# A change to a kernel

A Trainium2 kernel in raw Bass. Each change is traced through the code before it is run; then its result is given, and at the end why.

## The inputs

From the reference program:

~~~python
kernel_name = 'mk_conv_seq_d1_conv_nhwc768_a81cee'
_drawn_inputs = setup_inputs
def setup_inputs(seed: int = 0):
    np.random.seed(seed)
    _w = jnp.asarray
    def _rec_inputs():
        import jax
        import jax.numpy as jnp
        _gk = jax.random.key(seed)
        x = -4.65e-05 + 0.9999 * jax.random.normal(jax.random.fold_in(_gk, 1), (4, 128, 128, 768), jnp.float32)
        return x
    x = _rec_inputs()
    def _L0_conv_setup():
        import jax, jax.numpy as jnp
        import numpy as np
        B, H, W, C = (4, 128, 128, 768)
        NUM_BLOCKS = 8
        BLOCK = C // NUM_BLOCKS
        HSF = 1
        SCALE = 0.02
        LAMBD = 0.01
        HARD_FRAC = 1.0
        def softshrink(v, lambd):
            return jnp.where(v > lambd, v - lambd, jnp.where(v < -lambd, v + lambd, 0.0))
        key = jax.random.key(seed)
        ks = jax.random.split(key, 5)
        return {'x': jax.random.normal(ks[0], (B, H, W, C), dtype=jnp.float32), 'w1': SCALE * jax.random.normal(ks[1], (2, NUM_BLOCKS, BLOCK, BLOCK * HSF), dtype=jnp.float32), 'b1': SCALE * jax.random.normal(ks[2], (2, NUM_BLOCKS, BLOCK * HSF), dtype=jnp.float32), 'w2': SCALE * jax.random.normal(ks[3], (2, NUM_BLOCKS, BLOCK * HSF, BLOCK), dtype=jnp.float32), 'b2': SCALE * jax.random.normal(ks[4], (2, NUM_BLOCKS, BLOCK), dtype=jnp.float32)}
    _L0_conv_all = _L0_conv_setup()
    _L0_conv_in = {k: v for k, v in _L0_conv_all.items() if k in ('w1', 'b1', 'w2', 'b2', )}
    del _L0_conv_all
    return {
        "x": x,
        "L0_conv_w1": _L0_conv_in["w1"],
        "L0_conv_b1": _L0_conv_in["b1"],
        "L0_conv_w2": _L0_conv_in["w2"],
        "L0_conv_b2": _L0_conv_in["b2"],
    }
def setup_inputs(seed=0):
    import zlib
    import numpy as np
    out = dict(_drawn_inputs(seed))
    spreads = {}
    factors = {'L0_conv_b1': 8.0}
    for name, (base, spread) in spreads.items():
        noise = np.random.default_rng([zlib.crc32(name.encode()), seed]).standard_normal(out[name].shape)
        drawn = base * np.exp(spread * noise) if base else spread * noise
        out[name] = jnp.asarray(drawn.astype(out[name].dtype))
    for name, factor in factors.items():
        out[name] = (out[name] * factor).astype(out[name].dtype)
    return out
~~~

## The kernel

This version passes the check below. Parts that the changes do not touch are left out, as marked.

~~~python
from contextlib import ExitStack
import concourse.bass as bass
from concourse import mybir
ACT = mybir.ActivationFunctionType
ALU = mybir.AluOpType
F32 = mybir.dt.float32
F32R = mybir.dt.float32r
B, H, W, C = 4, 128, 128, 768
NB = 8
CB = C // NB
LAMBD = 0.01
HC = H // 2 + 1
HS = H // 2 - 1
HALF = 64
KW = W // 2 + 1
PAIRS = 2
STEPS = B * NB // PAIRS
BIG = 128
SMALL = 2 * CB - BIG
CUT = BIG - CB
CG = 4
LINE_SIZES = [CG] * 22 + [3, 2, 2, 1]
LINE_GROUPS = [(sum(LINE_SIZES[:i]), n) for i, n in enumerate(LINE_SIZES)]
NG = len(LINE_GROUPS)
assert sum(LINE_SIZES) == CB and NG % 2 == 0
RING = 5
# ... lines 27 to 42 stand in the diff
NU = len(GROUP_PAIRS)
EDGES = 1
PARTS = [(u, h) for u in range(NU) for h in range(-(-len(GROUP_PAIRS[u]) // 2))]
NP = len(PARTS)
LATE = 12
FOLD_ROWS = 10
FOLDS = -(-HALF // FOLD_ROWS)
# ... lines 50 to 55 stand in the diff
PIECES = HALF // LOAD_ROWS
STORES = 2 * len(STORE_AFTER)
COLS = {}
_at = 0
for _name, _n in (("fwd_w", W), ("fwd_w_odd", W), ("fwd_h", H), ("inv_h", H), ("inv_w_even", W), ("inv_w_odd", W),
                  ("merge_even", H), ("merge_odd", H)):
    COLS[_name] = (_at, _at + _n)
    _at += _n
TABLE = _at
FWD = 2 * W
MIX = {}
_at = 0
for _name, _n in (("w1_small_small", 2 * SMALL), ("w1_big", 2 * CB), ("w2_big", 2 * CB), ("w1_small_big", BIG),
                  ("w2_small", 2 * CB), ("b1", 2), ("b2", 2 * CB)):
    MIX[_name] = (_at, _at + _n)
    _at += _n
MIXED = _at
# ... lines 73 to 116 left out
def mixing_layout(w1, b1, w2, b2):
    import numpy as np
    w1, b1, w2, b2 = (np.asarray(a, dtype=np.float32) for a in (w1, b1, w2, b2))
    out = np.zeros((NB, 128, MIXED), np.float32)
    def part(name):
        a, b = MIX[name]
        return out[:, :, a:b]
    for name, w in (("w1_big", w1), ("w2_big", w2)):
# ... lines 125 to 127 left out
    for lo in (0, SMALL):
        rows = slice(lo, lo + SMALL)
        o = part("w1_small_big")
        o[:, rows, 0:CB], o[:, rows, CB:] = w1[1][:, CUT:], w1[0][:, CUT:, 0:CUT]
        o = part("w2_small")
        o[:, rows, 0:CB], o[:, rows, CB:] = w2[1][:, CUT:], w2[0][:, CUT:]
        part("w1_small_small")[:, rows, rows] = w1[0][:, CUT:, CUT:]
        part("b1")[:, rows, 1] = b1[1][:, CUT:]
# ... lines 136 to 138 left out
def build(nc, x, mix, table, out):
    with ExitStack() as ctx:
        def sb(name, shape, dt=F32):
# ... lines 142 to 168 stand in the diff
        cleared = sem("cleared")
        x_loaded = [[sem(f"x_loaded{p}_{i}") for i in range(PIECES)] for p in range(PAIRS)]
# ... lines 171 to 180 left out
        line_done = sem("line_done")
        line_act = sem("line_act")
        line_dve = sem("line_dve")
# ... lines 184 to 202 left out
        shrunk = sem("shrunk")
        merge_done = sem("merge_done")
# ... lines 205 to 227 stand in the diff
        Z_BANK, BIG_BANK, SMALL_BANK, OUT_BANK = 0, 1, 3, 4
        E_BANK = OUT_BANK + 1
        ROW0_BANK = 4
        def line_bank(stage, g):
            return (g + ROW0_BANK + 1) % 8 if stage == 0 else g % 8
        def row_bank(g):
# ... lines 234 to 249 stand in the diff
            c, n = LINE_GROUPS[g]
            return ring[g % RING][:, 0:n, 0:127], xs[p][:, 1:128, c:c + n].rearrange("p h c -> p c h")
        def pack_moves(g, a=0, b=128):
            c, n = LINE_GROUPS[g]
            return ring[g % RING][:, 0:n, a:b], ydg[:, a:b, c:c + n].rearrange("p k c -> p c k")
        def spectrum(kw):
            if kw in (0, KW - 1):
                return yedge, (0 if kw == 0 else 2)
            return ydg, 2 * kw
        def evens(u):
            return [a for a, _ in GROUP_PAIRS[u]]
        def odds(u):
            return [b for _, b in GROUP_PAIRS[u] if b is not None]
# ... lines 263 to 276 left out
        def out_banks(u, h):
            bank = OUT_BANK + 2 * out_set(u, h)
            return slice(bank, bank + 2)
        def set_before(u, h):
            return max([part_at(*o) for o in PARTS[:part_at(u, h) - 1] if out_set(*o) == out_set(u, h)], default=0)
        def small_rows(u):
            return BIG if odds(u) else SMALL
        def odd_rows(g):
            return max(HG * g, 1), min(HG * g + HG, H // 2)
        def mirror(t, a, b):
            return t[:, H - a:H - b:-1, :]
        with nc.Block() as block:
            @block.sync
            def _(sp):
                sp.dma_start(tab[:, 0:FWD], table[:, 0:FWD]).then_inc(fwd_loaded, 16)
                def load_x(n, b, p):
                    src = x[bass.ds(b, 1), :, :, bass.ds(n * CB, CB)].rearrange("o h w c -> (o w) h c")
                    for i in range(PIECES):
                        a, e = i * LOAD_ROWS, (i + 1) * LOAD_ROWS
                        for lo, hi in ((a, e + (e == HALF)), (H + 1 - e, H + 1 - max(a, 1))):
                            sp.dma_start(xs[p][:, lo:hi, :], src[:, lo:hi, :]).then_inc(x_loaded[p][i], 16)
                def load_weights(n):
                    sp.dma_start(wts[:], mix[bass.ds(n, 1)].rearrange("o p c -> (o p) c")).then_inc(weights_loaded, 16)
                load_x(0, 0, 0)
                sp.dma_start(tab[:, FWD:TABLE], table[:, FWD:TABLE]).then_inc(table_loaded, 16)
                load_weights(0)
                load_x(0, 1, 1)
                def step(t, last):
                    for p in range(PAIRS):
                        q = t * PAIRS + p
                        if p == PAIRS - 1 and not last:
                            sp.wait_ge(shrunk, NP * q + NP)
                            load_weights((q + 1) // B)
                        b = q % B
                        dst = out[bass.ds(b, 1), :, :, bass.ds(q // B * CB, CB)].rearrange("o h w c -> (o w) h c")
# ... lines 312 to 318 stand in the diff
                            a = e
                        sp.wait_ge(stored[p], (t + 1) * 16 * STORES)
                        if not last:
                            load_x((q + PAIRS) // B, (q + PAIRS) % B, p)
                with sp.Fori(0, STEPS - 1) as t:
                    step(t, False)
                step(STEPS - 1, True)
            @block.tensor
# ... lines 327 to 332 stand in the diff
                    for g in range(NG):
                        bank = line_bank(0, g)
# ... lines 335 to 341 stand in the diff
                        pe.wait_ge(line_pack_sems[who], PACKED_A[who] * q + upto(packer_a, g, who))
                        for j in range(LINE_GROUPS[g][1]):
                            o = ps[:, bank, j * 128:(j + 1) * 128]
                            slot = ring[g % RING][:, j, :]
                            pe.matmul(o[0:HALF], slot[:, 0:HALF], mat("fwd_w"), start=True, stop=True)
                            mm = pe.matmul(o[HALF:127], slot[:, HALF:127], mat("fwd_w_odd"), start=True, stop=True)
                        mm.then_inc(line_done, 1)
# ... lines 349 to 355 stand in the diff
                            pe.wait_ge(tail_packed, RING * q + g + 1)
                        for j in range(LINE_GROUPS[g][1]):
# ... lines 358 to 366 stand in the diff
                    if h == 0 and u in (1, 2):
                        pe.wait_ge(zbig_ready, NP * q + part_at(u - 1, 0))
# ... lines 369 to 373 left out
                    for k, kw in enumerate([a for a, _ in pairs] + [b for _, b in pairs if b is not None]):
                        t, s = spectrum(kw)
                        mm = pe.matmul(ps[:, z_bank(u, h), k * H:(k + 1) * H],
                                       t[:, s:s + 2, :].rearrange("p k c -> p (k c)")[:, 0:BIG], mat("fwd_h"),
                                       start=True, stop=True)
                    mm.then_inc(zbig_done, 1)
                def fwd_small(q, u):
                    if u > 1:
                        pe.wait_ge(zbig_ready, NP * q + last_part(u))
                    for k, pair in enumerate(GROUP_PAIRS[u]):
                        for i, kw in enumerate(pair):
                            if kw is not None:
                                t, s = spectrum(kw)
                                mm = pe.matmul(ps[i * SMALL:(i + 1) * SMALL, z_bank(u, "small"), k * H:(k + 1) * H],
                                               t[:, s + 1, CUT:CB], mat("fwd_h"), start=True, stop=True)
                    mm.then_inc(zsmall_done, 1)
                def mix1_whole(q, u):
# ... lines 391 to 394 left out
                    n = len(evens(u)) * H
                    for i in range(halves(u)):
                        cols = slice(i * n, (i + 1) * n)
                        o = ps[:, BIG_BANK + i, 0:n]
                        pe.matmul(o, w1_parts(w1lo)[1], zhi[:, cols], start=True, stop=False)
# ... lines 400 to 404 left out
                    for i in range(halves(u)):
                        cols = slice(i * n, (i + 1) * n)
                        mm = pe.matmul(ps[:, BIG_BANK + i, 0:n], w1_parts(w1hi)[1], zlo[:, cols], start=False, stop=False)
                    mm.then_inc(split_read, 1)
                    r = small_rows(u)
                    o = ps[0:r, SMALL_BANK, 0:n]
                    hi, lo = (w1_parts(w)[0][0:r, 0:r] for w in (w1hi, w1lo))
# ... lines 412 to 415 left out
                def mix1_columns(q, u):
                    n = len(evens(u)) * H
                    for i in range(halves(u)):
                        mm = pe.matmul(ps[i * SMALL:(i + 1) * SMALL, SMALL_BANK, 0:n],
                                       mix_part("w1_big")[:, BIG:2 * CB], zbig[u % 2][:, i * n:(i + 1) * n],
                                       start=False, stop=True)
                    mm.then_inc(small_mixed, 1)
                def mix1_rows(q, u):
                    n = len(evens(u)) * H
                    hi, lo = w1_parts(w1hi)[2], w1_parts(w1lo)[2]
                    zh, zl = zsmall_hi[u % 2], zsmall_lo[u % 2]
                    for w, z, stop in ((lo, zh, False), (hi, zh, False), (hi, zl, True)):
                        for i in range(halves(u)):
                            half = slice(i * SMALL, (i + 1) * SMALL)
                            mm = pe.matmul(ps[:, BIG_BANK + i, 0:n], w[half], z[half, 0:n], start=False, stop=stop)
                    mm.then_inc(big_mixed, 1)
                def mix2_outputs(u, h):
                    for k in range(len(part_pairs(u, h))):
                        for i in range(halves(u)):
                            yield (ps[:, out_banks(u, h).start + i, k * 2 * CB:(k + 1) * 2 * CB], 2 * h + k, i, k == 0)
                def mix2_whole(q, u):
                    pe.wait_ge(hbig_ready, NU * q + u + 1)
                    n = len(evens(u))
                    for h in range(-(-n // 2)):
                        if set_before(u, h):
                            pe.wait_ge(bias_done, NP * q + set_before(u, h))
                        for o, pair, i, first in mix2_outputs(u, h):
                            k = i * n + pair
                            mm = pe.matmul(o, hbig[:, k * H:(k + 1) * H], mix_part("w2_big"),
                                           start=first, stop=False, skip_group_check=True)
                    mm.then_inc(hbig_read, 1)
                def mix2_rows(q, u):
                    pe.wait_ge(hsmall_ready, NU * q + u + 1)
                    for h in range(-(-len(evens(u)) // 2)):
                        for o, pair, i, _ in mix2_outputs(u, h):
                            half = slice(i * SMALL, (i + 1) * SMALL)
                            mm = pe.matmul(o, hsmall[half, pair * H:(pair + 1) * H], mix_part("w2_small")[half],
                                           start=False, stop=True, skip_group_check=True)
                        mm.then_inc(mix2_done, 1)
                def merge(q):
                    pe.wait_ge(shrunk, NP * q + part_at(EDGES, 0))
                    pe.wait_ge(bias_done, NP * q + part_at(NU - 3, 0))
                    o = ps[:, E_BANK, 0:2 * CB].rearrange("p (k c) -> p k c", k=2)
                    pe.matmul(o, mat("merge_even"), edge[:, :, 0:CB], start=True, stop=False)
                    pe.matmul(o, mat("merge_odd"), edge[:, :, CB:2 * CB], start=False, stop=True).then_inc(merge_done, 1)
                def keep_warm(q, n):
# ... lines 462 to 490 stand in the diff
                    for p in range(PAIRS):
# ... lines 492 to 498 stand in the diff
                            if it == 1 and p == 0:
                                pe.wait_ge(signs_set, t + 1)
# ... lines 501 to 524 left out
                        inverse_lines(q)
                        first_rows(q)
                        for g in range(1, NF):
                            rows(q, g)
            @block.scalar
            def _(act):
                def pack_lines(q, p, g):
                    if g >= RING:
                        act.wait_ge(line_done, lines_before(q, 0, g - RING) + 1)
                    act.copy(*line_pack_moves(p, g)).then_inc(line_packed_act, 1)
# ... lines 535 to 551 stand in the diff
                    act.wait_ge(row0_copied, q + 1)
                    act.dma_start(ydg[127:128, :, :], row0[:]).then_inc(row0_moved, 16)
                    act.dma_start(yedge[127:128, 0:4:2, :],
                                  row0[0:2]).then_inc(row0_moved, 16)
                def early_pack(q, g):
                    act.wait_ge(shrunk, NP * q + last_part(NU - 3))
# ... lines 558 to 563 stand in the diff
                    dst = zbig[u % 2][:, 0:m * n].rearrange("p (i n) -> p i n", i=m)[:, :, 2 * h * H:2 * h * H + k]
                    act.copy(dst, ps[:, z_bank(u, h), 0:m * k].rearrange("p (i n) -> p i n", i=m)).then_inc(zbig_ready, 1)
                def round_big(q, u):
# ... lines 567 to 569 left out
                    n = halves(u) * len(evens(u)) * H
                    act.copy(zhi[:, 0:n], zbig[u % 2][:, 0:n]).then_inc(zhi_ready, 1)
                def round_small(q, u):
# ... lines 573 to 575 left out
                    n, r = len(GROUP_PAIRS[u]) * H, small_rows(u)
                    act.copy(zsmall_hi[u % 2][0:r, 0:n],
                             ps[0:r, z_bank(u, "small"), 0:n]).then_inc(zsmall_hi_ready, 1)
                def relu(q, u):
                    n, r, m = len(evens(u)) * H, small_rows(u), halves(u)
# ... lines 581 to 584 left out
                    act.activation(hbig[:, 0:m * n].rearrange("p (i n) -> p i n", i=m),
                                   ps[:, BIG_BANK:BIG_BANK + m, 0:n], ACT.Relu, bias=b1[:, 0:1]).then_inc(hbig_ready, 1)
# ... lines 587 to 589 left out
                    act.activation(hsmall[0:r, 0:n], ps[0:r, SMALL_BANK, 0:n], ACT.Relu,
                                   bias=b1[0:r, 1:2]).then_inc(hsmall_ready, 1)
                def step(t, last):
# ... lines 593 to 599 stand in the diff
                            w = wts[CB:BIG, a:b].rearrange("p (i c) -> p i c", i=2)[:, :, 0:CB]
                            act.mul(w, w, -1.0)
                            a = MIX["w1_small_big"][0]
                            w = wts[:, a:a + 2 * BIG].rearrange("p (i c) -> p i c", i=2)[:, :, 0:CB]
# ... lines 604 to 610 stand in the diff
                                for h in range(2):
                                    if (it, h) in PARTS:
# ... lines 613 to 621 left out
                        act.copy(ydg[:, 0:2, :].rearrange("p k c -> p (k c)"),
                                 ps[:, E_BANK, 0:2 * CB]).then_inc(merged, 1)
                        for g in range(2, RING):
# ... lines 625 to 631 stand in the diff
                            for g in range(RING):
                                pack_lines(q + 1, 1 - p, g)
                act.wait_ge(cleared, 1)
# ... lines 635 to 640 stand in the diff
            @block.vector
            def _(dve):
                def fold(q, p, i):
                    a, b = fold_rows(i)
                    xp, xm = xs[p][:, a:b, :], mirror(xs[p], a, b)
                    if i == FOLDS - 1:
                        edges = xs[p][:, 0:HALF + 1:HALF, :]
                        dve.tensor_tensor(edges, edges, edges, ALU.add)
                    dve.tensor_tensor(xp, xp, xm, ALU.add).then_inc(pair_sums, 1)
                    dve.wait_ge(pair_sums, FOLDS * q + i + 1)
                    dve.scalar_tensor_tensor(xm, xm, -2.0, xp, ALU.mult, ALU.add).then_inc(pairs_folded, 1)
                def pack_lines(q, p, g):
                    dve.wait_ge(line_done, lines_before(q, 0, g - RING) + 1)
                    dve.tensor_copy(*line_pack_moves(p, g)).then_inc(line_packed_dve, 1)
# ... lines 655 to 682 stand in the diff
                    n = halves(u) * len(evens(u)) * H
                    dve.tensor_tensor(zlo[:, 0:n], zbig[u % 2][:, 0:n], zhi[:, 0:n], ALU.subtract).then_inc(zlo_ready, 1)
                    n, r = len(GROUP_PAIRS[u]) * H, small_rows(u)
                    dve.wait_ge(zsmall_hi_ready, NU * q + u + 1)
                    dve.tensor_tensor(zsmall_lo[u % 2][0:r, 0:n], ps[0:r, z_bank(u, "small"), 0:n],
                                      zsmall_hi[u % 2][0:r, 0:n], ALU.subtract).then_inc(zsmall_ready, 1)
                def shrink(q, u, h):
                    pairs, m = part_pairs(u, h), halves(u)
                    ne, at = len(pairs), part_at(u, h)
                    n = m * ne * 2 * CB
                    v, c = biased[at % 2][:, 0:n], clamped[:, 0:n]
                    def parts(t):
                        return t.rearrange("p (i k c) -> p i k c", i=m, c=2 * CB)
                    d = ps[:, out_banks(u, h), 0:ne * 2 * CB][:, 0:m].rearrange("p i (k c) -> p i k c", c=2 * CB)
                    b2 = mix_part("b2").rearrange("p (i k c) -> p i k c", i=1, k=1).broadcast_to([128, m, ne, 2 * CB])
                    dve.wait_ge(mix2_done, NP * q + at)
# ... lines 699 to 705 stand in the diff
                    dve.wait_ge(clamp_done, NP * q + at)
                    first = 0
                    if (u, h) == (EDGES, 0):
                        dve.tensor_tensor(edge[:], parts(v)[:, :, 0, :], parts(c)[:, :, 0, :], ALU.subtract)
                        first = 1
                    lo = 2 * pairs[first][0]
                    dst = ydg[:, lo:lo + 2 * m * (ne - first), :].rearrange("p (k i r) c -> p i k (r c)", i=m, r=2)
                    dve.tensor_tensor(dst, parts(v)[:, :, first:ne, :], parts(c)[:, :, first:ne, :],
                                      ALU.subtract).then_inc(shrunk, 1)
                def add_halves(q, p, g):
                    a, b = odd_rows(g)
                    xm = mirror(xs[p], a, b)
                    u, v = (ps[:, row_bank(g) + i, 0:HG * CB].rearrange("p (h c) -> p h c", c=CB) for i in (0, 1))
# ... lines 719 to 738 stand in the diff
                        dve.wait_ge(x_loaded[p][piece], times * 32)
                def fold_in(q, t, p, it):
                    for i in FOLD_IN[it]:
# ... lines 742 to 748 stand in the diff
                    remainder(q, 0)
                    remainder(q, 1)
                def step(t, last):
                    for p in range(PAIRS):
                        q = t * PAIRS + p
                        fold_next = not (last and p == PAIRS - 1)
# ... lines 755 to 763 left out
                                fold_in(q, t, p, it)
                        dve.wait_ge(merged, q + 1)
# ... lines 766 to 802 stand in the diff
    import numpy as np
    import concourse.bacc as bacc
# ... lines 805 to 809 left out
    args = [nc.dram_tensor(f"in_{name}", a.shape, mybir.dt.from_np(a.dtype), kind="ExternalInput").ap()
            for name, a in arrays.items()]
    out = nc.dram_tensor("out", (B, H, W, C), F32, kind="ExternalOutput").ap()
# ... lines 813 to 815 left out
~~~

## The check

Each version is built for the chip and then run in the instruction-level simulator with its race detector on. The run must end, and the outputs must be finite and agree with the reference within bounds. A version can fail by a data race, a semaphore race, a deadlock, NaN or inf, wrong values, a read of memory that it has not written, or a refusal by the build. The simulator fills memory that was never written with NaN and refuses most reads of bytes that still belong to an earlier tile.

## Change 1, to the kernel above

~~~diff
--- before.py
+++ after.py
@@ -27,16 +27,19 @@
 def packer_a(g):
     return "act" if g < RING + 2 or g % 3 == 2 else "dve"
 def packer_h(g):
-    return "act" if g < RING or g % 3 == 2 else "dve"
-def mover(stage, g):
-    if stage == 0 and g < 4:
+    if g < RING or g in (10, 16, 22):
         return "act"
-    return "dve" if g % 2 else "act"
+    return "dve" if g % 2 else "pool"
+def mover(g):
+    return "dve" if g >= 4 and g % 2 else "act"
 def upto(owner, g, who):
     return sum(owner(i) == who for i in range(g + 1))
 PACKED_A = {who: upto(packer_a, NG - 1, who) for who in ("act", "dve")}
-PACKED_H = {who: upto(packer_h, NG - 1, who) for who in ("act", "dve")}
-MOVED = {who: [upto(lambda g, s=s: mover(s, g), NG - 1, who) for s in (0, 1)] for who in ("act", "dve")}
+PACKED_H = {who: upto(packer_h, NG - 1, who) for who in ("act", "dve", "pool")}
+MOVED = {who: upto(mover, NG - 1, who) for who in ("act", "dve")}
+UNITS = [(g, g + 1) for g in range(0, 22, 2)] + [(g,) for g in range(22, NG)]
+NUNITS = len(UNITS)
+UNIT_OF = {g: i for i, unit in enumerate(UNITS) for g in unit}
 GROUP_PAIRS = ([[(6, 7), (8, 9), (10, 11), (12, 13)], [(0, 64), (14, 15), (16, 17), (18, 19)]]
                + [[(k + i, k + i + 1) for i in range(0, 8, 2)] for k in range(20, 60, 8)]
                + [[(60, 61), (62, 63)], [(2, 3), (4, 5)], [(1, None)]])
@@ -50,6 +53,10 @@
 FOLD_IN = {1: (0, 1, 2), 2: (3,), 3: (4,), 4: (5,), 5: (6,)}
 HG = 5
 NF = HC // HG
+PLAIN = 4
+HEAD = HG * PLAIN
+TAIL = H - HEAD
+POOL_MINUS = (5, 7, 9, 11)
 FIRST_LINES = 22
 STORE_AFTER = (1, 3, 5, 7, 9, 11, 12)
 LOAD_ROWS = 16
@@ -142,27 +149,43 @@
             return ctx.enter_context(nc.sbuf_tensor(name, shape, dt))
         def sem(name):
             return ctx.enter_context(nc.semaphore(name))
+        def base():
+            return -(-nc.sbuf_base // 32) * 32
+        def over(name, shape, dt, at, words):
+            return nc.alloc_sbuf_tensor_at(name, shape, dt, offset=at + 4 * words)
+        area = base()
+        sb("area", [128, TAIL * CB])
+        ylo = over("ylo", [128, TAIL, CB], F32R, area, 0)
+        ucopy = over("ucopy", [128, TAIL, CB], F32, area, 0)
+        zbig = [over(f"zbig{j}", [128, 8 * H], F32, area, 8 * H * j) for j in range(2)]
+        zhi = over("zhi", [128, 8 * H], F32R, area, 16 * H)
+        zlo = over("zlo", [128, 8 * H], F32R, area, 24 * H)
+        zsmall_hi = [over(f"zsmall_hi{j}", [128, 4 * H], F32R, area, (32 + 4 * j) * H) for j in range(2)]
+        zsmall_lo = [over(f"zsmall_lo{j}", [128, 4 * H], F32R, area, (40 + 4 * j) * H) for j in range(2)]
+        hbig = over("hbig", [128, 8 * H], F32, area, 48 * H)
+        hsmall = over("hsmall", [128, 4 * H], F32, area, 56 * H)
+        biased = [over(f"biased{j}", [128, 8 * CB], F32, area, 60 * H + 8 * CB * j) for j in range(2)]
+        clamped = over("clamped", [128, 8 * CB], F32, area, 60 * H + 16 * CB)
+        edge = over("edge", [128, 2, 2 * CB], F32, area, 60 * H + 24 * CB)
+        assert 60 * H + 28 * CB == TAIL * CB
+        tab_at = base()
         tab = sb("tab", [128, TABLE])
+        odd_lo = over("odd_lo", [128, W], F32R, tab_at, COLS["inv_w_odd"][0])
+        odd_hi = sb("odd_hi", [128, W], F32R)
+        even_hi = sb("even_hi", [128, W], F32R)
+        even_lo = sb("even_lo", [128, W], F32R)
         xs = [sb(f"x{p}", [W, H, CB]) for p in range(PAIRS)]
+        y_at = base()
         ydg = sb("ydg", [128, 128, CB])
+        yhi = over("yhi", [128, 128, CB], F32R, y_at, 0)
         yedge = sb("yedge", [128, 4, CB])
         row0 = sb("row0", [128, CB])
+        turn = sb("turn", [1, 1])
+        ring = [sb(f"ring{j}", [128, CG, 128]) for j in range(RING)]
+        w1hi = sb("w1hi", [128, 3 * BIG], F32R)
+        wts_at = base()
         wts = sb("wts", [128, MIXED])
-        zbig = [sb(f"zbig{j}", [128, 8 * H]) for j in range(2)]
-        zhi = sb("zhi", [128, 8 * H], F32R)
-        zlo = sb("zlo", [128, 8 * H], F32R)
-        zsmall_hi = [sb(f"zsmall_hi{j}", [128, 4 * H], F32R) for j in range(2)]
-        zsmall_lo = [sb(f"zsmall_lo{j}", [128, 4 * H], F32R) for j in range(2)]
-        w1hi = sb("w1hi", [128, 3 * BIG], F32R)
-        w1lo = sb("w1lo", [128, 3 * BIG], F32R)
-        hbig = sb("hbig", [128, 8 * H])
-        hsmall = sb("hsmall", [128, 4 * H])
-        shrink_or_v = sb("shrink_or_v", [128, 3 * 4 * 2 * CB])
-        biased = [shrink_or_v[:, j * 8 * CB:(j + 1) * 8 * CB] for j in range(2)]
-        clamped = shrink_or_v[:, 16 * CB:24 * CB]
-        ucopy = [shrink_or_v[:, j * HG * CB:(j + 1) * HG * CB].rearrange("p (h c) -> p h c", c=CB) for j in range(4)]
-        edge = sb("edge", [128, 2, 2 * CB])
-        ring = [sb(f"ring{j}", [128, CG, 128]) for j in range(RING)]
+        w1lo = over("w1lo", [128, MIXED], F32R, wts_at, 0)
         ps = ctx.enter_context(nc.psum_tensor("ps", [128, 8, 512], F32))
         fwd_loaded = sem("fwd_loaded")
         table_loaded = sem("table_loaded")
@@ -205,23 +228,32 @@
         merged = sem("merged")
         packed_act = sem("packed_act")
         packed_dve = sem("packed_dve")
+        line_seen = sem("line_seen")
+        packed_pool = sem("packed_pool")
         tail_packed = sem("tail_packed")
         u_done = sem("u_done")
         v_done = sem("v_done")
         uv_ready = sem("uv_ready")
-        plus_ready = sem("plus_ready")
-        y_ready = sem("y_ready")
+        y_plus = sem("y_plus")
+        batch_ready = [sem(f"batch_ready{i}") for i in range(len(STORE_AFTER))]
+        inv_hi_ready = sem("inv_hi_ready")
+        inv_lo_ready = sem("inv_lo_ready")
+        head_moved = sem("head_moved")
+        hi_moved = sem("hi_moved")
+        lo_moved = sem("lo_moved")
         line_pack_sems = {"act": line_packed_act, "dve": line_packed_dve}
-        pack_sems = {"act": packed_act, "dve": packed_dve}
+        pack_sems = {"act": packed_act, "dve": packed_dve, "pool": packed_pool}
         line_sems = {"act": line_act, "dve": line_dve}
         def mat(name):
             a, b = COLS[name]
             return tab[:, a:b]
         def w1_parts(t):
+            if t is w1lo:
+                return tuple(t[:, a:a + BIG] for a in (MIX[n][0] for n in ("w1_small_small", "w1_big", "w1_small_big")))
             return t[:, 0:BIG], t[:, BIG:2 * BIG], t[:, 2 * BIG:3 * BIG]
         def w1_sources():
             a, b = MIX["w1_small_small"][0], MIX["w1_small_big"][0]
-            return (wts[:, a:a + 2 * BIG], slice(0, 2 * BIG)), (wts[:, b:b + BIG], slice(2 * BIG, 3 * BIG))
+            return ((slice(a, a + 2 * BIG), slice(0, 2 * BIG)), (slice(b, b + BIG), slice(2 * BIG, 3 * BIG)))
         def mix_part(name):
             a, b = MIX[name]
             return wts[:, a:b]
@@ -234,16 +266,33 @@
             return 2 * ((g + 1) % 4)
         def lines_before(q, stage, g):
             return 2 * NG * q + stage * NG + g
-        def moved_count(q, stage, g, who):
-            return sum(MOVED[who]) * q + (MOVED[who][0] if stage else 0) + upto(lambda i: mover(stage, i), g, who)
-        def wait_moved(engine, q, stage, g):
-            who = mover(stage, g)
-            engine.wait_ge(line_sems[who], moved_count(q, stage, g, who))
-        def line_moves(stage, g):
+        def moved_count(q, g, who):
+            return MOVED[who] * q + upto(mover, g, who)
+        def wait_moved(engine, q, g):
+            who = mover(g)
+            engine.wait_ge(line_sems[who], moved_count(q, g, who))
+        def batch_of(g):
+            return next(i for i, last in enumerate(STORE_AFTER) if g <= last)
+        def batch_part(g):
+            return 2 if g == NF - 1 else 1
+        def wait_batch(engine, q, g):
+            engine.wait_ge(batch_ready[batch_of(g)], 2 * q + 4)
+        def wait_unit(engine, q, g):
+            engine.wait_ge(head_moved, NUNITS * q + UNIT_OF[g] + 1)
+            engine.wait_ge(lo_moved, NUNITS * q + UNIT_OF[g] + 1)
+        def line_moves(g):
             c, n = LINE_GROUPS[g]
-            rows = 127 if stage == 0 else 128
-            return (ydg[0:rows, :, c:c + n],
-                    ps[0:rows, line_bank(stage, g), 0:n * 128].rearrange("p (c k) -> p k c", c=n))
+            return (ydg[0:127, :, c:c + n],
+                    ps[0:127, line_bank(0, g), 0:n * 128].rearrange("p (c k) -> p k c", c=n))
+        def unit_parts(i):
+            unit = UNITS[i]
+            c, n = LINE_GROUPS[unit[0]]
+            bank, n = line_bank(1, unit[0]), n * len(unit)
+            d = ps[:, bank:bank + len(unit), 0:n * 128 // len(unit)].rearrange("p b (c k) -> p k (b c)", k=128)
+            return slice(c, c + n), d[:, 0:HEAD], d[:, HEAD:H]
+        def ucopy_of(g):
+            a, b = odd_rows(g)
+            return ydg[:, a:b, :] if g < PLAIN else ucopy[:, a - HEAD:b - HEAD, :]
         def fold_rows(i):
             return max(FOLD_ROWS * i, 1), min(FOLD_ROWS * i + FOLD_ROWS, HALF)
         def line_pack_moves(p, g):
@@ -312,7 +361,7 @@
                         a = 0
                         for g in STORE_AFTER:
                             e = HG * (g + 1)
-                            sp.wait_ge(y_ready, NF * q + NF + g + 1)
+                            wait_batch(sp, q, g)
                             sp.dma_start(dst[:, a:e, :], xs[p][:, a:e, :]).then_inc(stored[p], 16)
                             lo, hi = H - min(e, H // 2) + 1, H - max(a, 1) + 1
                             sp.dma_start(dst[:, lo:hi, :], xs[p][:, lo:hi, :]).then_inc(stored[p], 16)
@@ -327,6 +376,7 @@
             def _(pe):
                 def forward_lines(q, p):
                     pe.wait_ge(uv_ready, NF * q + NF - 3)
+                    pe.wait_ge(y_plus, NF * q + PLAIN)
                     pe.wait_ge(pairs_folded, FOLDS * (q + 1))
                     pe.matmul(ps[:, ROW0_BANK, 0:CB], mat("fwd_w"), xs[p][:, 0, :],
                               start=True, stop=True).then_inc(row0_done, 1)
@@ -335,7 +385,7 @@
                         if g == 7:
                             pe.wait_ge(row0_copied, q + 1)
                         elif g > 7:
-                            wait_moved(pe, q, 0, g - 8)
+                            wait_moved(pe, q, g - 8)
                         elif g % 2:
                             pe.wait_ge(uv_ready, NF * q + NF - 3 + (g + 1) // 2)
                         who = packer_a(g)
@@ -349,7 +399,7 @@
                 def inverse_lines(q):
                     for g in range(NG):
                         if g >= 8:
-                            wait_moved(pe, q, 1, g - 8)
+                            wait_unit(pe, q, g - 8)
                         who = packer_h(g)
                         pe.wait_ge(pack_sems[who], PACKED_H[who] * q + upto(packer_h, g, who))
                         if g < RING:
@@ -358,9 +408,9 @@
                             mm = pe.matmul(ps[:, line_bank(1, g), j * 128:(j + 1) * 128], ring[g % RING][:, j, :],
                                            mat("inv_h"), start=True, stop=True)
                         mm.then_inc(line_done, 1)
-                def lines_moved(q, stage, g=NG - 1):
+                def lines_moved(q):
                     for who in ("act", "dve"):
-                        pe.wait_ge(line_sems[who], moved_count(q, stage, g, who))
+                        pe.wait_ge(line_sems[who], moved_count(q, NG - 1, who))
                 def fwd_big(q, u, h):
                     if u == EDGES and h == 0:
                         pe.wait_ge(edges_copied, q + 1)
@@ -462,29 +512,35 @@
                     pe.wait_ge(zsmall_ready, NU * q + NU)
                     for i in range(n):
                         pe.matmul(ps[:, Z_BANK, 0:H], mat("inv_h"), mat("fwd_h"), start=True, stop=True)
+                def split_rows(o, hi, lo, a, b, cols):
+                    yh, yl = yhi[:, a:b, cols], ylo[:, a - HEAD:b - HEAD, cols]
+                    pe.matmul(o, lo, yh, start=True, stop=False)
+                    pe.matmul(o, hi, yh, start=False, stop=False)
+                    return pe.matmul(o, hi, yl, start=False, stop=True)
+                def odd_part(q, g, cols):
+                    a, b = odd_rows(g)
+                    o = ps[:, row_bank(g) + 1, 0:(b - a) * CB].rearrange("p (h c) -> p h c", c=CB)[:, :, cols]
+                    return split_rows(o, odd_hi[:], odd_lo[:], HC + a - 1, HC + b - 1, cols)
+                def even_part(q, g, cols):
+                    o = ps[:, row_bank(g), 0:HG * CB].rearrange("p (h c) -> p h c", c=CB)[:, :, cols]
+                    a, b = HG * g, HG * g + HG
+                    if g < PLAIN:
+                        return pe.matmul(o, mat("inv_w_even"), ydg[:, a:b, cols], start=True, stop=True)
+                    return split_rows(o, even_hi[:], even_lo[:], a, b, cols)
                 def rows(q, g):
-                    bank = row_bank(g)
                     if g >= 4:
                         pe.wait_ge(uv_ready, NF * q + NF + g - 3)
-                    a, b = odd_rows(g)
-                    pe.matmul(ps[:, bank + 1, 0:(b - a) * CB], mat("inv_w_odd"),
-                              ydg[:, HC + a - 1:HC + b - 1, :].rearrange("p h c -> p (h c)"),
-                              start=True, stop=True).then_inc(v_done, 1)
-                    pe.matmul(ps[:, bank, 0:HG * CB], mat("inv_w_even"),
-                              ydg[:, HG * g:HG * g + HG, :].rearrange("p h c -> p (h c)"),
-                              start=True, stop=True).then_inc(u_done, 1)
+                    odd_part(q, g, slice(0, CB)).then_inc(v_done, 1)
+                    even_part(q, g, slice(0, CB)).then_inc(u_done, 1)
                 def first_rows(q):
-                    a, b = odd_rows(0)
                     c = LINE_GROUPS[FIRST_LINES][0]
-                    v, u = (ps[:, row_bank(0) + i, 0:n * CB].rearrange("p (h c) -> p h c", c=CB)
-                            for i, n in ((1, b - a), (0, HG)))
-                    yv, yu = ydg[:, HC + a - 1:HC + b - 1, :], ydg[:, 0:HG, :]
-                    lines_moved(q, 1, FIRST_LINES - 1)
-                    pe.matmul(v[:, :, 0:c], mat("inv_w_odd"), yv[:, :, 0:c], start=True, stop=True)
-                    pe.matmul(u[:, :, 0:c], mat("inv_w_even"), yu[:, :, 0:c], start=True, stop=True)
-                    lines_moved(q, 1)
-                    pe.matmul(v[:, :, c:CB], mat("inv_w_odd"), yv[:, :, c:CB], start=True, stop=True).then_inc(v_done, 1)
-                    pe.matmul(u[:, :, c:CB], mat("inv_w_even"), yu[:, :, c:CB], start=True, stop=True).then_inc(u_done, 1)
+                    wait_unit(pe, q, FIRST_LINES - 1)
+                    pe.wait_ge(inv_lo_ready, 1)
+                    odd_part(q, 0, slice(0, c))
+                    even_part(q, 0, slice(0, c))
+                    wait_unit(pe, q, NG - 1)
+                    odd_part(q, 0, slice(c, CB)).then_inc(v_done, 1)
+                    even_part(q, 0, slice(c, CB)).then_inc(u_done, 1)
                 pe.wait_ge(fwd_loaded, 16)
                 pe.wait_ge(cleared, 1)
                 with pe.Fori(0, STEPS) as t:
@@ -492,7 +548,7 @@
                         q = t * PAIRS + p
                         forward_lines(q, p)
                         pe.wait_ge(table_loaded, 16)
-                        lines_moved(q, 0)
+                        lines_moved(q)
                         pe.wait_ge(row0_moved, 32 * (q + 1))
                         for it in range(NU):
                             fwd_big(q, it, 0)
@@ -535,17 +591,24 @@
                 def pack(q, g):
                     act.wait_ge(line_done, lines_before(q, 1, g - RING) + 1)
                     act.copy(*pack_moves(g)).then_inc(packed_act, 1)
-                def lines(q, p, stage):
+                def lines(q, p):
                     for g in range(NG):
-                        if mover(stage, g) == "act":
-                            act.wait_ge(line_done, lines_before(q, stage, g) + 1)
-                            act.copy(*line_moves(stage, g)).then_inc(line_act, 1)
-                        n = g + (RING if stage else RING)
-                        if n < NG and (packer_h if stage else packer_a)(n) == "act":
-                            if stage:
-                                pack(q, n)
-                            else:
-                                pack_lines(q, p, n)
+                        if mover(g) == "act":
+                            act.wait_ge(line_done, lines_before(q, 0, g) + 1)
+                            act.copy(*line_moves(g)).then_inc(line_act, 1)
+                        n = g + RING
+                        if n < NG and packer_a(n) == "act":
+                            pack_lines(q, p, n)
+                def inverse_lines(q):
+                    for g in range(NG):
+                        n = g + RING
+                        if n < NG and packer_h(n) == "act":
+                            pack(q, n)
+                        if g == UNITS[UNIT_OF[g]][-1]:
+                            cols, head, tail = unit_parts(UNIT_OF[g])
+                            act.wait_ge(line_done, lines_before(q, 1, g) + 1)
+                            act.copy(ydg[:, 0:HEAD, cols], head).then_inc(head_moved, 1)
+                            act.copy(yhi[:, HEAD:H, cols], tail).then_inc(hi_moved, 1)
                 def move_row0(q):
                     act.wait_ge(row0_done, q + 1)
                     act.copy(row0[:], ps[:, ROW0_BANK, 0:CB]).then_inc(row0_copied, 1)
@@ -558,6 +621,9 @@
                     act.copy(*pack_moves(g, LATE, 128)).then_inc(packed_act, 1)
                 def copy_big(q, u, h):
                     act.wait_ge(zbig_done, NP * q + part_at(u, h))
+                    if u == 0 and h == 0:
+                        act.wait_ge(y_plus, NF * q + NF)
+                        wait_batch(act, q - 1, POOL_MINUS[-1])
                     if u >= 2:
                         act.wait_ge(big_mixed, NU * q + u - 1)
                     k, n, m = len(part_pairs(u, h)) * H, len(evens(u)) * H, halves(u)
@@ -593,7 +659,7 @@
                     for p in range(PAIRS):
                         q = t * PAIRS + p
                         move_row0(q)
-                        lines(q, p, 0)
+                        lines(q, p)
                         if p == 0:
                             act.wait_ge(weights_loaded, (t + 1) * 16)
                             a, b = MIX["w1_big"][0], MIX["w2_big"][1]
@@ -604,7 +670,7 @@
                             act.mul(w, w, -1.0).then_inc(signs_set, 1)
                             act.wait_ge(signs_set, t + 1)
                             for w, to in w1_sources():
-                                mm = act.copy(w1hi[:, to], w)
+                                mm = act.copy(w1hi[:, to], wts[:, w])
                             mm.then_inc(w1hi_ready, 1)
                         for it in range(NU + 1):
                             if it < NU:
@@ -625,7 +691,7 @@
                             early_pack(q, g)
                         act.wait_ge(merged, q + 1)
                         act.wait_ge(shrunk, NP * q + NP)
-                        lines(q, p, 1)
+                        inverse_lines(q)
                         if not (last and p == PAIRS - 1):
                             act.wait_ge(pairs_folded, FOLDS * (q + 2))
                             act.wait_ge(line_done, lines_before(q + 1, 0, 0))
@@ -635,6 +701,9 @@
                 act.wait_ge(pairs_folded, FOLDS)
                 for g in range(RING):
                     pack_lines(0, 0, g)
+                act.wait_ge(table_loaded, 16)
+                act.copy(odd_hi[:], mat("inv_w_odd"))
+                act.copy(even_hi[:], mat("inv_w_even")).then_inc(inv_hi_ready, 1)
                 with act.Fori(0, STEPS - 1) as t:
                     step(t, False)
                 step(STEPS - 1, True)
@@ -655,28 +724,33 @@
                 def pack(q, g):
                     dve.wait_ge(line_done, lines_before(q, 1, g - RING) + 1)
                     dve.tensor_copy(*pack_moves(g)).then_inc(packed_dve, 1)
-                def lines(q, p, stage):
+                def lines(q, p):
                     for g in range(NG):
-                        if mover(stage, g) == "dve":
-                            dve.wait_ge(line_done, lines_before(q, stage, g) + 1)
-                            dve.tensor_copy(*line_moves(stage, g)).then_inc(line_dve, 1)
-                        if stage == 0:
-                            n = g + RING
-                            if n < NG and packer_a(n) == "dve":
-                                pack_lines(q, p, n)
-                        else:
-                            n = g + RING
-                            if n < NG and packer_h(n) == "dve":
-                                pack(q, n)
+                        if mover(g) == "dve":
+                            dve.wait_ge(line_done, lines_before(q, 0, g) + 1)
+                            dve.tensor_copy(*line_moves(g)).then_inc(line_dve, 1)
+                        n = g + RING
+                        if n < NG and packer_a(n) == "dve":
+                            pack_lines(q, p, n)
+                def inverse_lines(q):
+                    for g in range(NG):
+                        n = g + RING
+                        if n < NG and packer_h(n) == "dve":
+                            pack(q, n)
+                        if g == UNITS[UNIT_OF[g]][-1]:
+                            cols, _, tail = unit_parts(UNIT_OF[g])
+                            dve.wait_ge(hi_moved, NUNITS * q + UNIT_OF[g] + 1)
+                            dve.tensor_tensor(ylo[:, :, cols], tail, yhi[:, HEAD:H, cols],
+                                              ALU.subtract).then_inc(lo_moved, 1)
                 def copy_edges(q):
                     for who in ("act", "dve"):
-                        dve.wait_ge(line_sems[who], moved_count(q, 0, NG - 1, who))
+                        dve.wait_ge(line_sems[who], moved_count(q, NG - 1, who))
                     dve.tensor_copy(yedge[0:HALF, 0:4:2, :], ydg[0:HALF, 0:2, :])
                     dve.tensor_copy(yedge[HALF:127, 1:4:2, :], ydg[HALF:127, 0:2, :]).then_inc(edges_copied, 1)
                 def split_weights(t):
                     dve.wait_ge(w1hi_ready, t + 1)
                     for w, to in w1_sources():
-                        mm = dve.tensor_tensor(w1lo[:, to], w, w1hi[:, to], ALU.subtract)
+                        mm = dve.tensor_tensor(w1lo[:, w], wts[:, w], w1hi[:, to], ALU.subtract)
                     mm.then_inc(w1lo_ready, 1)
                 def remainder(q, u):
                     dve.wait_ge(zhi_ready, NU * q + u + 1)
@@ -699,7 +773,7 @@
                     if at > 1:
                         dve.wait_ge(shrunk, NP * q + at - 1)
                     else:
-                        dve.wait_ge(y_ready, NF * q + NF)
+                        dve.wait_ge(y_plus, NF * q + NF)
                     dve.tensor_tensor(parts(v), d, b2, ALU.add).then_inc(bias_done, 1)
                     dve.wait_ge(bias_done, NP * q + at)
                     dve.tensor_scalar(c, v, LAMBD, -LAMBD, ALU.min, ALU.max).then_inc(clamp_done, 1)
@@ -719,20 +793,18 @@
                     dve.wait_ge(v_done, NF * q + g + 1)
                     dve.scalar_tensor_tensor(xm, xm, 0.5, v[:, 0:b - a, :], ALU.mult, ALU.add)
                     dve.wait_ge(u_done, NF * q + g + 1)
-                    if g >= 4:
-                        dve.wait_ge(y_ready, NF * q + NF + g - 3)
                     lo = a - HG * g
                     for h in (0, HALF):
                         if HG * g <= h < HG * g + HG:
                             dve.scalar_tensor_tensor(xs[p][:, h, :], xs[p][:, h, :], 0.5, u[:, h - HG * g, :],
                                                      ALU.mult, ALU.add)
-                    dve.scalar_tensor_tensor(ucopy[g % 4][:, 0:b - a, :], xs[p][:, a:b, :], 0.5, u[:, lo:lo + b - a, :],
+                    dve.scalar_tensor_tensor(ucopy_of(g), xs[p][:, a:b, :], 0.5, u[:, lo:lo + b - a, :],
                                              ALU.mult, ALU.add).then_inc(uv_ready, 1)
                 def subtract(q, p, g):
                     a, b = odd_rows(g)
                     xm = mirror(xs[p], a, b)
-                    dve.wait_ge(plus_ready, NF * q + g + 1)
-                    dve.tensor_tensor(xm, ucopy[g % 4][:, 0:b - a, :], xm, ALU.subtract).then_inc(y_ready, 1)
+                    dve.wait_ge(y_plus, NF * q + NF + g + 1)
+                    dve.tensor_tensor(xm, ucopy_of(g), xm, ALU.subtract).then_inc(batch_ready[batch_of(g)], batch_part(g))
                 def wait_loaded(p, times, i):
                     a, b = fold_rows(i)
                     for piece in range(a // LOAD_ROWS, (b - 1) // LOAD_ROWS + 1):
@@ -742,7 +814,7 @@
                         wait_loaded(1 - p, t + 1 + p, i)
                         fold(q + 1, 1 - p, i)
                 def to_mixing(q, t, p):
-                    lines(q, p, 0)
+                    lines(q, p)
                     copy_edges(q)
                     if p == 0:
                         split_weights(t)
@@ -766,37 +838,62 @@
                         dve.wait_ge(shrunk, NP * q + NP)
                         for g in range(RING):
                             dve.tensor_copy(*pack_moves(g, 0, LATE)).then_inc(tail_packed, 1)
-                        lines(q, p, 1)
+                        inverse_lines(q)
                         for g in range(NF + 2):
                             if g < NF:
                                 add_halves(q, p, g)
-                            if g >= 2:
+                            if g >= 2 and g - 2 not in POOL_MINUS:
                                 subtract(q, p, g - 2)
                         if fold_next:
                             to_mixing(q + 1, t + p, 1 - p)
                 dve.memset(yedge[:], 0.0).then_inc(cleared, 1)
                 dve.memset(clamped[0:1, 0:1], 0.0).then_inc(uv_ready, NF)
-                dve.memset(clamped[0:1, 1:2], 0.0).then_inc(y_ready, NF)
+                dve.memset(clamped[0:1, 1:2], 0.0).then_inc(y_plus, NF)
+                for i, ready in enumerate(batch_ready):
+                    dve.memset(clamped[0:1, 2 + i:3 + i], 0.0).then_inc(ready, 2)
                 dve.wait_ge(uv_ready, NF)
-                dve.wait_ge(y_ready, NF)
+                dve.wait_ge(y_plus, NF)
+                for ready in batch_ready:
+                    dve.wait_ge(ready, 2)
                 dve.wait_ge(cleared, 1)
                 for i in range(FOLDS):
                     wait_loaded(0, 1, i)
                     fold(0, 0, i)
                 to_mixing(0, 0, 0)
+                dve.wait_ge(inv_hi_ready, 1)
+                dve.tensor_tensor(odd_lo[:], mat("inv_w_odd"), odd_hi[:], ALU.subtract)
+                dve.tensor_tensor(even_lo[:], mat("inv_w_even"), even_hi[:], ALU.subtract).then_inc(inv_lo_ready, 1)
                 with dve.Fori(0, STEPS - 1) as t:
                     step(t, False)
                 step(STEPS - 1, True)
             @block.gpsimd
             def _(pool):
+                def pack(q, g):
+                    pool.wait_ge(line_seen, PACKED_H["pool"] * q + upto(packer_h, g, "pool"))
+                    pool.wait_ge(line_done, lines_before(q, 1, g - RING) + 1)
+                    pool.tensor_tensor(turn[:], turn[:], turn[:], ALU.mult).then_inc(line_seen, 1)
+                    pool.tensor_copy(*pack_moves(g)).then_inc(packed_pool, 1)
+                def add(q, p, g):
+                    a, b = odd_rows(g)
+                    pool.wait_ge(uv_ready, NF * q + NF + g + 1)
+                    pool.tensor_tensor(xs[p][:, a:b, :], ucopy_of(g), mirror(xs[p], a, b), ALU.add).then_inc(y_plus, 1)
+                def subtract(q, p, g):
+                    a, b = odd_rows(g)
+                    xm = mirror(xs[p], a, b)
+                    pool.wait_ge(y_plus, NF * q + NF + g + 1)
+                    pool.tensor_tensor(xm, ucopy_of(g), xm, ALU.subtract).then_inc(batch_ready[batch_of(g)], 1)
                 def step(t):
                     for p in range(PAIRS):
                         q = t * PAIRS + p
+                        for g in range(RING, NG):
+                            if packer_h(g) == "pool":
+                                pack(q, g)
                         for g in range(NF):
-                            a, b = odd_rows(g)
-                            pool.wait_ge(uv_ready, NF * q + NF + g + 1)
-                            pool.tensor_tensor(xs[p][:, a:b, :], ucopy[g % 4][:, 0:b - a, :], mirror(xs[p], a, b),
-                                               ALU.add).then_inc(plus_ready, 1)
+                            add(q, p, g)
+                            if g in POOL_MINUS:
+                                subtract(q, p, g)
+                pool.memset(turn[:], 0.0).then_inc(line_seen, 1)
+                pool.wait_ge(line_seen, 1)
                 with pool.Fori(0, STEPS) as t:
                     step(t)
 def kernel(x, L0_conv_w1, L0_conv_b1, L0_conv_w2, L0_conv_b2):
~~~

### Trace

1. The diff in order.
- `packer_h` gains "pool"; `mover(g)` covers only the forward lines; UNITS pairs line groups.
- PLAIN=4, HEAD=20, TAIL=108, POOL_MINUS=(5,7,9,11).
- SBUF: one `area` holds the mixing buffers, `ylo` and `ucopy`; `odd_lo` lies over `tab`, `yhi` over `ydg`, `w1lo` over `wts`.
- Semaphores: `y_plus`, seven `batch_ready`, `head_moved`, `hi_moved`, `lo_moved`, `line_seen`, `packed_pool`, `inv_hi_ready`, `inv_lo_ready`.
- SP waits per batch. PE gets split fp32r inverse rows and unit waits. ACT moves head and hi. DVE makes lo. Pool packs, adds and subtracts.

2. Space, in bytes per partition. Before: tab 4096, xs 98304, ydg 49152, yedge 1536, row0 384, wts 1026 words padded to 4128, zbig 8192, zhi, zlo, zsmall_hi and zsmall_lo 16384, w1hi and w1lo 3072, hbig 4096, hsmall 2048, shrink 9216, edge 1536, ring 10240: 212384. After: area 41472, tab 4096, three splits 1536, xs 98304, ydg 49152, yedge 1536, row0 384, turn up to 32, ring 10240, w1hi 1536, wts 4128: 212416. The Trainium skill's SBUF page gives about 208 KiB usable, 212992. It fits. The assert holds: 60*128+28*96 = 10368 = 108*96.

3. Units. LINE_SIZES gives NG=26, so there are 11 pairs and 4 singles, 15 units. Unit 0 uses banks 0-1, unit 10 (20,21) banks 4-5, and 22..25 use banks 6,7,0,1. In `p k (b c)`, b has step 512 and c has 4 steps of 128, so they merge; for singles b=1, the kind of size-one merge that `(o w)` already makes. Columns run 8i to 8i+8, then 88-91, 91-93, 93-95, 95-96. This closes.

4. Can PE overwrite a bank that ACT or DVE still reads? ACT copies head, then tail to `yhi`; DVE waits `hi_moved` and reads the tail. PE at g=8 needs `head_moved` and `lo_moved` at 15q+1, g=10 needs 15q+2, g=25 needs unit 8. ACT may read unit i+1 while DVE reads unit i, on different banks. `first_rows` uses banks 2,3, last used by unit 9, covered by the wait on unit 10. The last unit's wait covers rows 1, 2 and 3 on banks 4-5, 6-7 and 0-1. No collision.

5. Can the packs deadlock? DVE packs 5 after group 0, then closes unit 0, packs 7 after group 2, and so on to 25 after group 20. Pool packs 6,8,12,14,18,20,24 (7 per q); ACT adds 10,16,22 to its five early ones (8). ACT at g=5 packs 10 after group 5, which needs only DVE's pack 5. A paired unit i needs group 2i+1, which needs unit i-4; the single units need groups 22 to 25, which need unit 7 or 8. There is no cycle. `line_seen` starts at 1; the waits are 1..7, then 8, each met by the previous increment.

6. Who orders Pool's pack reads of `ydg`? Group 6 waits for `line_done` of group 1, whose matmul waited for `tail_packed`, which DVE gave after `merged` and `shrunk`. Bank 5 for group 5 follows the same way, since DVE waits on `merged` before pack 5. Unit writes touch only columns whose groups are already multiplied.

7. Is the area safe within a step? The first `ylo` write covers columns 0:8 of every row, over zbig, hbig, edge and the rest. It follows `hi_moved`, which follows `line_done` of stage-1 group 1. The PSUM page says matmuls complete in program order, so mix and merge reads have ended; ACT's reads are earlier on its FIFO queue.

8. `ucopy` over `ylo`: g=4 writes area rows 0:5 after `u_done` of g=4, whose even matmuls read exactly those rows. The last goes to row 44; odd parts read `ylo` from row 45. For g<4 `ucopy` is `ydg` rows 1..19, read by PE only in the plain even part of that g. Partial halves in `first_rows` increment only after both column ranges. This closes.

9. Is the area safe across steps? ACT's first zbig write at q waits `y_plus` >= 13q+13 (all adds of q-1) and `batch_ready[5]` >= 2q+2, so Pool's subtract 11 is done, earlier ones before it. DVE's subtract 12 reads words 3840-4223, overlapping zsmall_hi[0] at 4096. ACT's write needs PE's forward results, PE needs `line_dve` of q, and DVE issues that after subtract 12. Closed. At q=0 the batch wait evaluates to 2, met by the memsets.

10. `ydg` rows 1..19 against the next forward moves: PE waits `y_plus` >= 13q+4, the four plain adds of q-1, and `uv_ready` 13q+10, add_halves of g=9. DVE's subtract 3 stands at loop trip 5, before it. `line_done` and `row0_done` carry this to ACT, DVE and the row DMA.

11. Batches: (0,1),(2,3),...,(10,11) add one each; g=12 adds 2. Totals are 2 initial plus 2 per q; SP waits 2q+4. Could q+1 count for a late Pool subtract? DVE's shrink at q+1 waits for all 13 adds of q, and Pool's add 12 follows subtract 11 in each core. No. Pool's subtract waits `y_plus`, so the plus rows are stored finished; rows 0 and 64 are written by DVE before `uv_ready`.

12. `w1lo` in place: sources are columns 0:256 and 512:640. `w1_parts(w1lo)` returns 0:128, 128:256, 512:640, in the order of w1hi. `mix1_columns` reads w1_big's last 64 columns, 256:320, untouched. Weights reload every t after all `shrunk` of an odd q, so each split starts fresh and PE's reads are over. The middle lines of mix1 are left out; the printed ones agree.

13. Inverse tables: ACT copies hi after `table_loaded`; DVE writes `odd_lo` over inv_w_odd after `inv_hi_ready`; PE waits `inv_lo_ready`. No printed line uses mat("inv_w_odd") afterwards. even_lo is separate, so the plain matrix survives for g<4. lo*yh, hi*yh, hi*yl omit only lo*lo. Rows 20..127 of `yhi` and 0..107 of `ylo` are written as F32R before the reads.

14. PSUM bits: each split's first matmul clears its bank's bits, then sets its own columns; the 88-column group is complete before the 8-column group starts. Pool touches only SBUF; `turn` is set to zero before its first read.

15. Forecast: no fault stands. The riskiest access is the reuse of `area` for zbig while Pool may still read `ucopy`; `wait_batch(act, q - 1, POOL_MINUS[-1])` with the `y_plus` wait closes it. What remains is builder behaviour over aliased tensors and a space margin of about 400 bytes.

Verdict before the run: it passes the check (chance of passing: 84 in 100).

### Result

The version passed the check. It also gave the right result on a Trainium2 chip.

## Why change 1 passed

A near version failed with a data race:

~~~text
RaceCondition: Single-core race (core 0)
READ(turn) without proper synchronization with prior op WRITE(turn) which is Pool instruction #7, but this READ is only synchronized with Pool instructions through #5.
Prior Instruction I-6428 :  PL TensorTensor wait:S[line_done]>=R[Pool_tmp_6425] out=[dt.float32@turn_set:[[1, 1], [1, 1]]] in=[dt.float32@turn_set:[[1, 1], [1, 1]], dt.float32@turn_set:[[1, 1], [1, 1]]] op=AluOpType.mult  update:S[line_seen]++1
[cut]
~~~

From that version to this one:

~~~diff
--- before.py
+++ after.py
@@ -870,7 +870,7 @@
             def _(pool):
                 def pack(q, g):
+                    pool.wait_ge(line_seen, PACKED_H["pool"] * q + upto(packer_h, g, "pool"))
                     pool.wait_ge(line_done, lines_before(q, 1, g - RING) + 1)
                     pool.tensor_tensor(turn[:], turn[:], turn[:], ALU.mult).then_inc(line_seen, 1)
-                    pool.wait_ge(line_seen, 1)
                     pool.tensor_copy(*pack_moves(g)).then_inc(packed_pool, 1)
                 def add(q, p, g):
~~~

The place where the near version broke is `turn`. Each Pool `pack` runs `pool.tensor_tensor(turn[:], turn[:], turn[:], ALU.mult)`, which reads the byte range the previous pack wrote.

The near version had only `pool.wait_ge(line_seen, 1)`, placed after that multiply. The startup memset already brings `line_seen` to 1, so this wait covers no later multiply. The message names I-6428, a `TensorTensor` writing `turn_set` and incrementing `line_seen`, as the prior write. It says the later READ is synchronized only through #5, not #7. The reader is cut, likely the next pack's multiply.

The passing line is `pool.wait_ge(line_seen, PACKED_H["pool"] * q + upto(packer_h, g, "pool"))`. With 7 Pool packs per q, the k-th waits for 7q+k. The memset plus 7q+k-1 earlier multiplies give exactly 7q+k, so every earlier write of `turn` has completed and the wait can always be met.

The deciding rule comes from the message: the checker wants a wait or an explicit drain even between two Pool instructions when the later one reads what the earlier one wrote. The GPSIMD page asks for a wait when a different core wrote the data. `turn` is one partition, so one core does both; harm from the near version on a chip is not run. This version gave the right result on a chip.

The trace in hindsight. The forecast was right. Step 5 came nearest: it counted the `line_seen` waits, "the waits are 1..7, then 8", and found each met, but only as a deadlock question. Step 14 covered only the first read of `turn`; no step asked who orders each multiply after the previous one. Step 15 named the `area` reuse as riskiest, which the near run does not test. Step 12 says mix1 lines are left out. The pass settles step 15's two doubts: the build accepts the aliased tensors, and the 212416 bytes fit.

To carry over. When a Pool instruction in a loop reads what the previous trip wrote, check that a semaphore wait before it counts up with the trips, or that an explicit drain stands between the two; a constant already met by a startup increment orders none of the trips' writes.
